# A change to a kernel

A Trainium2 kernel in Tile for eight cores. Each change is traced through the code before it is run; then its result is given, and at the end why.

## The inputs

From the reference program:

~~~python
kernel_name = 'mk_conv_preact_d1_conv_nchw384_r2_6287c4'
_drawn_inputs = setup_float32
def setup_float32(seed: int=0):
    np.random.seed(seed)
    _w = jnp.asarray
    def _rec_inputs():
        import jax
        import jax.numpy as jnp
        _gk = jax.random.key(0)
        x = -0.0001538 + 1 * jax.random.normal(jax.random.fold_in(_gk, 1), (16, 192, 32, 32), jnp.float32)
        return x
    x = _rec_inputs()
    def _L0_conv_setup():
        import jax, jax.numpy as jnp
        import numpy as np
        DIM = 192
        DIM_HEAD = 32
        NUM_HEAD = DIM // DIM_HEAD
        SCALE = DIM_HEAD ** (-0.5)
        key = jax.random.key(0)
        k1, k2, k3, k4 = jax.random.split(key, 4)
        x = jax.random.normal(k1, (16, DIM, 32, 32), dtype=jnp.float32)
        qkv_w = jax.random.normal(k2, (3 * DIM, DIM), dtype=jnp.float32) * DIM ** (-0.5)
        proj_w = jax.random.normal(k3, (DIM, DIM), dtype=jnp.float32) * DIM ** (-0.5)
        proj_b = jax.random.normal(k4, (DIM,), dtype=jnp.float32) * 0.01
        return {'x': x, 'qkv_w': qkv_w, 'proj_w': proj_w, 'proj_b': proj_b}
    _L0_conv_all = _L0_conv_setup()
    _L0_conv_in = {k: v for k, v in _L0_conv_all.items() if k in ('qkv_w', 'proj_w', 'proj_b')}
    del _L0_conv_all
    return {'x': x, 'L0_conv_qkv_w': _L0_conv_in['qkv_w'], 'L0_conv_proj_w': _L0_conv_in['proj_w'], 'L0_conv_proj_b': _L0_conv_in['proj_b']}
def setup_float32(seed=0):
    import zlib
    import numpy as np
    out = dict(_drawn_inputs(seed))
    spreads = {}
    factors = {'L0_conv_proj_b': 6.007}
    for name, (base, spread) in spreads.items():
        noise = np.random.default_rng([zlib.crc32(name.encode()), seed]).standard_normal(out[name].shape)
        drawn = base * np.exp(spread * noise) if base else spread * noise
        out[name] = jnp.asarray(drawn.astype(out[name].dtype))
    for name, factor in factors.items():
        out[name] = (out[name] * factor).astype(out[name].dtype)
    return out
def setup_inputs():
    return {k: jnp.asarray(v).astype(jnp.bfloat16) for k, v in setup_float32(0).items()}
~~~

## The kernel

This version passes the check below.

~~~python
import numpy as np
import ml_dtypes
from concourse import mybir
from concourse.libnrt import PhysicalAddress, get_dma_mask_from_physical, logical_to_physical_core_id
BF16 = mybir.dt.bfloat16
F32 = mybir.dt.float32
ACT = mybir.ActivationFunctionType
ALU = mybir.AluOpType
AX = mybir.AxisListType
ENG = mybir.EngineType
NB = 2
H = 96
N = 1024
QC = 256
KB = 8
NG = 8
LAG = 3
PAIRED = (3, 5)
UNPAIRED = (0, 1, 6, 7)
ND = 3 * (len(PAIRED) + len(UNPAIRED))
SCALE = 32 ** -0.5
EPS = 1e-5
def input_shard_spec():
    return {"x": (("core_a", "core_b", "hbm"), None, None, None)}
def _constants():
    bf = np.zeros((128, 128 + 96), np.float32)
    bf[:, 0:128] = np.eye(128)
    for j in range(3):
        bf[:, 128 + 42 * j:128 + 42 * j + (10, 10, 12)[j]] = 1.0
    g = np.zeros((128, 2 * 96 + 32), np.float32)
    for p in range(128):
        for c in range(192):
            if c // 6 == p // 4:
                g[p, c] = 1.0 / 6.0
    g[96:128, 192:224] = np.eye(32)
    return np.concatenate([bf.astype(ml_dtypes.bfloat16), g.view(ml_dtypes.bfloat16)], axis=1)
def kernel(tc, ins, outs):
    nc = tc.nc
    x, wqkv, wp, pb = (ins["x"], ins["L0_conv_qkv_w"], ins["L0_conv_proj_w"], ins["L0_conv_proj_b"])
    out = outs[0]
    cst_d = nc.inline_tensor(_constants(), name="cst")
    xv = x.rearrange("b (h p) a w -> b p h (a w)", h=2)
    outv = out.rearrange("(r b) (h p) a w -> b h p r (a w)", b=2, h=2)
    with (
        tc.sbuf_pool(name="const", bufs=1) as cp,
        tc.sbuf_pool(name="big", bufs=1) as bp,
        tc.sbuf_pool(name="work", bufs=2) as wk,
        tc.sbuf_pool(name="ptp", bufs=8) as ptp,
        tc.sbuf_pool(name="psp", bufs=4) as psp,
        tc.psum_pool(name="sps", bufs=2) as sps,
        tc.psum_pool(name="odps", bufs=1) as odps,
        tc.psum_pool(name="otps", bufs=1) as otps,
    ):
        recv = [bp.tile([H, 8, 512], BF16, name=f"recv{g}") for g in range(NG)]
        with tc.collective(
            replica_groups=[list(range(8))], shared_outs=[r[:] for r in recv], sems=NG
        ) as cc:
          with tc.manual_schedule():
            xt = [bp.tile([H, 2, N], BF16, name=f"x{b}") for b in range(NB)]
            wn = cp.tile([H, 6, 192], BF16, name="wn")
            wpn = cp.tile([H, 2, 192], BF16, name="wpn")
            cst = cp.tile([128, 224 + 448], BF16, name="cst_s")
            cbf = cst[:, 0:224]
            cg = cst[:, 224:672].bitcast(F32)
            pbt = cp.tile([H, 2], BF16, name="pbt")
            xs = [bp.tile([128, 1536], BF16, name=f"xs{b}") for b in range(NB)]
            epst = cp.tile([H, 1], F32, name="epst")
            nc.gpsimd.memset(epst[:], EPS)
            zero = cp.tile([128, 512], BF16, name="zero")
            nc.vector.memset(zero[:], 0.0)
            nc.scalar.preload_act_table_set("natural_log_exp_and_others")
            xsv = x.rearrange("b c a w -> b (c a w)").rearrange("b (p f) -> b p f", p=128)
            nc.sync.dma_start(out=xs[0][:], in_=xsv[0])
            nc.scalar.dma_start(out=cst[:], in_=cst_d[:, :])
            nc.sync.dma_start(out=wn[:].rearrange("p k c -> p (k c)"), in_=wqkv.rearrange("(p k) c -> p (k c)", p=H))
            nc.sync.dma_start(out=xt[0][:], in_=xv[0])
            nc.sync.dma_start(out=wpn[:].rearrange("p k c -> p (k c)"), in_=wp.rearrange("(p k) c -> p (k c)", p=H))
            nc.sync.dma_start(out=xs[1][:], in_=xsv[1])
            nc.sync.dma_start(out=xt[1][:], in_=xv[1])
            nc.sync.dma_start(out=pbt[:], in_=pb.rearrange("(k p) -> p k", p=H))
            ident = cbf[:H, 0:96]
            wt = cp.tile([H, 2, 576], BF16, name="wt")
            wpt = cp.tile([H, 2, 192], BF16, name="wpt")
            xn = [bp.tile([H, 2, N], BF16, name=f"xn{b}") for b in range(NB)]
            gstat = [bp.tile([128, 2, 2], F32, name=f"gs{b}") for b in range(NB)]
            bst = [bp.tile([128, 3, 6], F32, name=f"bst{b}") for b in range(NB)]
            def gn_stats(b, c):
                nc.vector.bn_stats(out=bst[b][:, c, :], in_=xs[b][:, c * 512:(c + 1) * 512])
            def gn_aggr(b, n):
                m = gstat[b][:, 0, :]
                nc.vector.bn_aggr(out=m, in_=bst[b][:, 0:n])
                nc.vector.scalar_tensor_tensor(out=m[:, 1:2], in0=m[:, 0:1], scalar=m[:, 0:1], in1=m[:, 1:2],
                                               op0=ALU.mult, op1=ALU.add)
            def gn_sums_act(b):
                junk = wk.tile([128, 2, 512], BF16, name="gnjunk", bufs=1)
                m = gstat[b][:, 1, :]
                nc.scalar.activation(out=junk[:, 0], in_=xs[b][:, 1024:1536], func=ACT.Copy, scale=1.0 / 1024, accum_out=m[:, 0:1])
                nc.scalar.activation(out=junk[:, 1], in_=xs[b][:, 1024:1536], func=ACT.Square, scale=1.0 / 32, accum_out=m[:, 1:2])
            def gn_coeffs(b):
                ps = otps.tile([H, 2, 2], F32, name="oth")
                n = 2 if b == 0 else 1
                for hh in range(2):
                    for k in range(n):
                        nc.tensor.matmul(out=ps[:, hh, :], lhsT=cg[:, hh * 96:hh * 96 + 96],
                                         rhs=gstat[b][:, k, :], start=k == 0, stop=k == n - 1)
                gm = wk.tile([H, 2, 2], F32, name="gm")
                nc.vector.tensor_scalar(out=gm[:], in0=ps[:], scalar1=3.0 / (n + 1), scalar2=None, op0=ALU.mult)
                var = wk.tile([H, 2], F32, name="gnvar")
                for hh in range(2):
                    nc.vector.scalar_tensor_tensor(out=var[:, hh:hh + 1], in0=gm[:, hh, 0:1], scalar=gm[:, hh, 0:1],
                                                   in1=gm[:, hh, 1:2], op0=ALU.mult, op1=ALU.subtract)
                rs = wk.tile([H, 2], F32, name="gnrs")
                nc.vector.tensor_scalar(out=var[:], in0=var[:], scalar1=-1.0, scalar2=0.0, op0=ALU.mult, op1=ALU.max)
                if b == 0:
                    lg = wk.tile([H, 2], F32, name="gnln")
                    nc.scalar.activation(out=lg[:], in_=var[:], func=ACT.Ln, bias=epst[:, 0:1])
                    nc.scalar.activation(out=rs[:], in_=lg[:], func=ACT.Exp, scale=-0.5)
                else:
                    half = wk.tile([H, 2], F32, name="gnhalf")
                    nc.gpsimd.memset(half[:], -0.5)
                    nc.gpsimd.tensor_scalar(out=var[:], in0=var[:], scalar1=EPS, scalar2=None, op0=ALU.add)
                    nc.gpsimd.tensor_tensor(out=rs[:], in0=var[:], in1=half[:], op=ALU.pow)
                nb = wk.tile([H, 2], F32, name="gnnb")
                nc.vector.scalar_tensor_tensor(out=nb[:], in0=gm[:, :, 0], scalar=-1.0, in1=rs[:], op0=ALU.mult, op1=ALU.mult)
                return rs, nb
            def gn_apply(eng, b, hh, rs, nb, c0, c1):
                eng.tensor_scalar(out=xn[b][:, hh, c0:c1], in0=xt[b][:, hh, c0:c1],
                                  scalar1=rs[:, hh:hh + 1], scalar2=nb[:, hh:hh + 1], op0=ALU.mult, op1=ALU.add)
            kt = [[bp.tile([H, 2, QC], BF16, name=f"kt{b}_{c}") for c in range(4)] for b in range(NB)]
            qt = [[bp.tile([H, 2, QC], BF16, name=f"qt{b}_{c}") for c in range(4)] for b in range(NB)]
            vt = [[bp.tile([128, 2, 192], BF16, name=f"vt{b}_{c}") for c in range(4)] for b in range(NB)]
            def qk_mm(ps, b, c, w0):
                for hh in range(2):
                    for ch in range(2):
                        nc.tensor.matmul(out=ps[:, hh * QC:(hh + 1) * QC],
                                         lhsT=wt[:, ch, w0 + hh * 96:w0 + hh * 96 + 96],
                                         rhs=xn[b][:, ch, c * QC:(c + 1) * QC], start=ch == 0, stop=ch == 1)
            def k_item(b, c):
                ps = otps.tile([H, 512], F32, name="oth")
                qk_mm(ps, b, c, 192)
                nc.vector.tensor_copy(out=kt[b][c][:].rearrange("p h q -> p (h q)"), in_=ps[:])
            def q_item(b, c):
                ps = otps.tile([H, 512], F32, name="oth")
                qk_mm(ps, b, c, 0)
                nc.vector.tensor_copy(out=qt[b][c][:].rearrange("p h q -> p (h q)"), in_=ps[:])
            def v_item(b, pr):
                ps = otps.tile([128, 2, 256], F32, name="oth")
                for k in range(2):
                    t0 = (pr * 2 + k) * 128
                    for ch in range(2):
                        nc.tensor.matmul(out=ps[:, k, 0:192], lhsT=xn[b][:, ch, t0:t0 + 128],
                                         rhs=wt[:, ch, 384:576], start=ch == 0, stop=ch == 1)
                nc.vector.tensor_copy(out=vt[b][pr][:], in_=ps[:, :, 0:192])
            def unit(u):
                return u // 32, (u // 8) % 4, u % 8
            s_tiles, p_tiles, ps_tiles, od_tiles, at_tiles = {}, {}, {}, {}, {}
            def qk(u):
                b, c, kb = unit(u)
                st = sps.tile([128, 3, 2, QC], F32, name="sps")
                s_tiles[u] = st
                for hh in range(2):
                    for j in range(3):
                        nc.tensor.matmul(out=st[:, j, hh, :],
                                         lhsT=kt[b][kb // 2][32 * j:32 * j + 32, hh, (kb % 2) * 128:(kb % 2) * 128 + 128],
                                         rhs=qt[b][c][32 * j:32 * j + 32, hh, :], start=True, stop=True)
            def expo(u):
                pt = ptp.tile([128, 3, 2, QC], BF16, name="pt")
                p_tiles[u] = pt
                nc.scalar.activation(out=pt[:].rearrange("p a b c -> p (a b c)"),
                                     in_=s_tiles[u][:].rearrange("p a b c -> p (a b c)"), func=ACT.Exp, scale=SCALE)
            def pair_add(u):
                t = psp.tile([128, 3, 512], BF16, name="psum2")
                ps_tiles[u] = t
                nc.vector.tensor_tensor(out=t[:].rearrange("p a b -> p (a b)"),
                                        in0=p_tiles[u - 1][:].rearrange("p a b c -> p (a b c)"),
                                        in1=p_tiles[u][:].rearrange("p a b c -> p (a b c)"), op=ALU.add)
            dq = []
            dcount = {}
            def av(u):
                b, c, kb = unit(u)
                g = u // 8
                if kb == 0:
                    od_tiles[g] = odps.tile([128, 512], F32, name="od")
                    dcount[g] = 0
                od = od_tiles[g]
                v = vt[b][kb // 2]
                def d_one():
                    if dq:
                        src, j = dq.pop(0)
                        nc.tensor.matmul(out=od[96:128, :], lhsT=cbf[:, 128 + 32 * j:160 + 32 * j], rhs=src(j),
                                         start=dcount[g] == 0, stop=dcount[g] == ND - 1, skip_group_check=True,
                                         tile_position=(0, 96))
                        dcount[g] += 1
                if kb in UNPAIRED:
                    dq.extend((lambda j: p_tiles[u][:, j].rearrange("p a b -> p (a b)"), j) for j in range(3))
                elif kb in PAIRED:
                    dq.extend((lambda j: ps_tiles[u][:, j, :], j) for j in range(3))
                for hh in range(2):
                    for j in range(3):
                        h = hh * 3 + j
                        nc.tensor.matmul(out=od[32 * j:32 * j + 32, hh * QC:(hh + 1) * QC],
                                         lhsT=v[:, kb % 2, 32 * h:32 * h + 32],
                                         rhs=p_tiles[u][:, j, hh, :], start=(kb == 0 and hh == 0),
                                         stop=(kb == 7), skip_group_check=True, tile_position=(0, 32 * j))
                    if hh == 0:
                        d_one()
                if len(dq) > (1 if kb in (2, 4) else 0):
                    d_one()
                if kb in (0, 1, 6) and len(dq) > 1:
                    d_one()
                while kb == 7 and dq:
                    d_one()
            ods_tiles, rt_tiles, rb_tiles = {}, {}, {}
            def od_copy(g):
                t = wk.tile([128, 512], F32, name="ods")
                ods_tiles[g] = t
                nc.vector.tensor_copy(out=t[:], in_=od_tiles[g][:])
            def recip(g):
                tp = otps.tile([128, 4, 32], F32, name="oth")
                for k in range(4):
                    nc.tensor.transpose(out=tp[:, k, :], in_=ods_tiles[g][96:128, k * 128:(k + 1) * 128],
                                        identity=cg[96:128, 192:224])
                rt = wk.tile([128, 4, 3], BF16, name="rt")
                with nc.allow_low_precision(reason="bf16 softmax denominators"):
                    nc.vector.reciprocal(out=rt[:], in_=tp[:, :, 0:30:10])
                re = wk.tile([128, 4, 3, 32], BF16, name="re")
                nc.vector.tensor_copy(out=re[:], in_=rt[:].unsqueeze(3).broadcast_to([128, 4, 3, 32]))
                rt_tiles[g] = re
            def norm(g):
                rb = otps.tile([H, 512], F32, name="oth")
                rt = rt_tiles[g]
                for k in range(4):
                    nc.tensor.matmul(out=rb[:, k * 128:(k + 1) * 128],
                                     lhsT=rt[:, k].rearrange("p a b -> p (a b)"),
                                     rhs=cbf[:, 0:128], start=True, stop=True)
                at = wk.tile([H, 2, QC], BF16, name="at", bufs=3)
                at_tiles[g] = at
                nc.vector.tensor_tensor(out=at[:].rearrange("p h q -> p (h q)"), in0=ods_tiles[g][0:96, :], in1=rb[:], op=ALU.mult)
            def proj(g):
                b, c = g // 4, g % 4
                ps = otps.tile([H, 2, QC], F32, name="oth")
                for oh in range(2):
                    for ih in range(2):
                        nc.tensor.matmul(out=ps[:, oh, :], lhsT=wpt[:, ih, oh * 96:oh * 96 + 96],
                                         rhs=at_tiles[g][:, ih, :], start=ih == 0, stop=ih == 1)
                y = bp.tile([H, 2, QC], BF16, name=f"y{g}")
                for oh in range(2):
                    nc.vector.scalar_tensor_tensor(out=y[:, oh, :], in0=ps[:, oh, :], scalar=pbt[:, oh:oh + 1],
                                                   in1=xt[b][:, oh, c * QC:(c + 1) * QC], op0=ALU.add, op1=ALU.add)
                return y
            def send(g, y):
                b, c = g // 4, g % 4
                yf = y[:].rearrange("p h q -> p (h q)")
                for arm in tc.SwitchCoreId([ENG.Pool, ENG.SP], n=128):
                    base = arm.logical - arm.logical % 8
                    r = arm.logical % 8
                    if r:
                        dst = PhysicalAddress.from_phys(logical_to_physical_core_id(base))
                        cc.remote_dma(recv[g][:, r, :], yf, remote_sem=cc.sems[g], pid=dst.pnc, routing_id=dst.rid,
                                      dma_engine_mask=get_dma_mask_from_physical(arm.pa.phys, dst.phys))
                    else:
                        inc = sum(get_dma_mask_from_physical(logical_to_physical_core_id(base + k), arm.pa.phys).bit_count()
                                  for k in range(1, 8))
                        if g == 0:
                            cc.wait_entry_barrier(synchronizes=[recv[0][:]])
                        for h in range(2):
                            nc.sync.dma_start(out=outv[b, h, :, 0, c * QC:(c + 1) * QC], in_=y[:, h, :])
                        cc.wait_inc(cc.sems[g], inc, acquire=[recv[g][:]])
                        rv = recv[g][:].rearrange("p r (h q) -> p r h q", h=2)
                        for h in range(2):
                            nc.sync.dma_start(out=outv[b, h, :, 1:8, c * QC:(c + 1) * QC], in_=rv[:, 1:8, h, :])
            def copy_w(eng, ch, c0, c1, tp):
                n = (c1 - c0) // 6
                eng(out=wt[:, ch, c0:c1].rearrange("c (p k) -> c p k", k=6),
                    in_=tp[:, ch, 0:576].rearrange("c (k p) -> c p k", k=6)[:, c0 // 6:c1 // 6, :])
            def warm(n):
                for _ in range(n):
                    nc.tensor.matmul(out=wps[:], lhsT=zero[:, 0:128], rhs=zero[:], start=True, stop=True)
            wps = odps.tile([128, 512], F32, name="od")
            warm(6)
            tp = sps.tile([H, 3, 1024], BF16, name="sps")
            gn_stats(0, 0)
            gn_sums_act(0)
            gn_stats(0, 1)
            gn_aggr(0, 2)
            for ch in range(2):
                for k in range(6):
                    nc.tensor.transpose(out=tp[:, ch, k * 96:(k + 1) * 96], in_=wn[:, k, ch * 96:(ch + 1) * 96],
                                        identity=ident)
                copy_w(nc.scalar.copy, ch, 0, 576, tp)
            warm(4)
            rs, nb = gn_coeffs(0)
            warm(4)
            gn_apply(nc.vector, 0, 0, rs, nb, 0, 256)
            nc.scalar.activation(out=xn[0][:, 1, 0:256], in_=xt[0][:, 1, 0:256], func=ACT.Identity, scale=rs[:, 1:2], bias=nb[:, 1:2])
            pk = [sps.tile([H, 512], F32, name="sps") for _ in range(2)]
            qk_mm(pk[0], 0, 0, 192)
            qk_mm(pk[1], 0, 0, 0)
            nc.scalar.copy(out=kt[0][0][:].rearrange("p h q -> p (h q)"), in_=pk[0][:])
            gn_apply(nc.vector, 0, 0, rs, nb, 256, 512)
            nc.vector.tensor_copy(out=qt[0][0][:].rearrange("p h q -> p (h q)"), in_=pk[1][:])
            gn_apply(nc.vector, 0, 1, rs, nb, 256, 512)
            for hh in range(2):
                gn_apply(nc.vector, 0, hh, rs, nb, 512, 1024)
            tp2 = otps.tile([H, 2, 192], BF16, name="oth")
            for k in range(2):
                for ch in range(2):
                    nc.tensor.transpose(out=tp2[:, ch, k * 96:(k + 1) * 96], in_=wpn[:, k, ch * 96:(ch + 1) * 96],
                                        identity=ident)
            for ch in range(2):
                nc.vector.tensor_copy(out=wpt[:, ch, :].rearrange("c (p k) -> c p k", k=2),
                                      in_=tp2[:, ch, :].rearrange("c (k p) -> c p k", k=2))
            items = {}
            def at_period(i, f, *a):
                items.setdefault(i, []).append((f, a))
            for i, it in enumerate([(k_item, 0, 1), (v_item, 0, 0), (k_item, 0, 2), (v_item, 0, 1), (k_item, 0, 3),
                                    (q_item, 0, 1), (v_item, 0, 2), (v_item, 0, 3)]):
                at_period(i, *it)
            at_period(9, q_item, 0, 2)
            at_period(10, q_item, 0, 3)
            for k, i in enumerate((6, 7, 8)):
                at_period(i, gn_stats, 1, k)
            at_period(9, gn_aggr, 1, 3)
            co = {}
            def coeffs1():
                co[1] = gn_coeffs(1)
            def apply1(hh):
                gn_apply(nc.gpsimd, 1, hh, co[1][0], co[1][1], 0, N)
            at_period(13, coeffs1)
            at_period(13, apply1, 0)
            at_period(13, apply1, 1)
            b1 = [(k_item, 1, c) for c in range(4)] + [(q_item, 1, c) for c in range(4)] + [(v_item, 1, c) for c in range(4)]
            for i, it in zip([15, 16, 17, 18, 22, 23, 24, 25, 26, 29, 30, 31], b1):
                at_period(i, *it)
            NU = NG * 8
            qk(0)
            for i in range(NU + LAG + 4):
                if i + 1 < NU:
                    qk(i + 1)
                if i < NU:
                    expo(i)
                    if i % 8 in PAIRED:
                        pair_add(i)
                ua = i - LAG
                if ua >= 8 and ua % 8 == 0:
                    recip(ua // 8 - 1)
                if 0 <= ua < NU:
                    av(ua)
                    if ua % 8 == 7:
                        od_copy(ua // 8)
                if ua >= 8 and ua % 8 == 0:
                    norm(ua // 8 - 1)
                if ua >= 9 and ua % 8 == 1:
                    g = ua // 8 - 1
                    send(g, proj(g))
                for f, a in items.pop(i, []):
                    f(*a)
~~~

## The check

Each version is built for the chip and then run in the instruction-level simulator with its race detector on. The run must end, and the outputs must be finite and agree with the reference within bounds. A version can fail by a data race, a semaphore race, a deadlock, NaN or inf, wrong values, a read of memory that it has not written, or a refusal by the build. The simulator fills memory that was never written with NaN and refuses most reads of bytes that still belong to an earlier tile. Tile gives a tile its slot at its first write; tiles of one tag take their slots in the order in which the code first writes them, while other ready work may be reordered; a deadlock over slots is found when the kernel is built.

## Change 1, to the kernel above

~~~diff
--- before.py
+++ after.py
@@ -15,9 +15,9 @@
 KB = 8
 NG = 8
 LAG = 3
-PAIRED = (3, 5)
-UNPAIRED = (0, 1, 6, 7)
-ND = 3 * (len(PAIRED) + len(UNPAIRED))
+PAIRED = ((1, 3, 5, 7),) * 4 + ((3, 5),) * 4
+UNPAIRED = tuple(tuple(k for k in range(8) if k not in p and k + 1 not in p) for p in PAIRED)
+ND = tuple(3 * (len(p) + len(u)) for p, u in zip(PAIRED, UNPAIRED))
 SCALE = 32 ** -0.5
 EPS = 1e-5
 def input_shard_spec():
@@ -97,14 +97,16 @@
                 nc.scalar.activation(out=junk[:, 0], in_=xs[b][:, 1024:1536], func=ACT.Copy, scale=1.0 / 1024, accum_out=m[:, 0:1])
                 nc.scalar.activation(out=junk[:, 1], in_=xs[b][:, 1024:1536], func=ACT.Square, scale=1.0 / 32, accum_out=m[:, 1:2])
             def gn_coeffs(b):
-                ps = otps.tile([H, 2, 2], F32, name="oth")
+                ps = otps.tile([H, 2, 2, 2], F32, name="oth")
                 n = 2 if b == 0 else 1
                 for hh in range(2):
-                    for k in range(n):
-                        nc.tensor.matmul(out=ps[:, hh, :], lhsT=cg[:, hh * 96:hh * 96 + 96],
-                                         rhs=gstat[b][:, k, :], start=k == 0, stop=k == n - 1)
+                    nc.tensor.matmul(out=ps[:, hh, 0:n, :].rearrange("p n k -> p (n k)"), lhsT=cg[:, hh * 96:hh * 96 + 96],
+                                     rhs=gstat[b][:, 0:n, :].rearrange("p n k -> p (n k)"), start=True, stop=True)
                 gm = wk.tile([H, 2, 2], F32, name="gm")
-                nc.vector.tensor_scalar(out=gm[:], in0=ps[:], scalar1=3.0 / (n + 1), scalar2=None, op0=ALU.mult)
+                if n == 2:
+                    nc.vector.tensor_tensor(out=gm[:], in0=ps[:, :, 0, :], in1=ps[:, :, 1, :], op=ALU.add)
+                else:
+                    nc.vector.tensor_scalar(out=gm[:], in0=ps[:, :, 0, :], scalar1=1.5, scalar2=None, op0=ALU.mult)
                 var = wk.tile([H, 2], F32, name="gnvar")
                 for hh in range(2):
                     nc.vector.scalar_tensor_tensor(out=var[:, hh:hh + 1], in0=gm[:, hh, 0:1], scalar=gm[:, hh, 0:1],
@@ -188,26 +190,22 @@
                     if dq:
                         src, j = dq.pop(0)
                         nc.tensor.matmul(out=od[96:128, :], lhsT=cbf[:, 128 + 32 * j:160 + 32 * j], rhs=src(j),
-                                         start=dcount[g] == 0, stop=dcount[g] == ND - 1, skip_group_check=True,
+                                         start=dcount[g] == 0, stop=dcount[g] == ND[g] - 1, skip_group_check=True,
                                          tile_position=(0, 96))
                         dcount[g] += 1
-                if kb in UNPAIRED:
+                if kb in UNPAIRED[g]:
                     dq.extend((lambda j: p_tiles[u][:, j].rearrange("p a b -> p (a b)"), j) for j in range(3))
-                elif kb in PAIRED:
+                elif kb in PAIRED[g]:
                     dq.extend((lambda j: ps_tiles[u][:, j, :], j) for j in range(3))
                 for hh in range(2):
+                    if hh == 0 or len(dq) > 2:
+                        d_one()
                     for j in range(3):
                         h = hh * 3 + j
                         nc.tensor.matmul(out=od[32 * j:32 * j + 32, hh * QC:(hh + 1) * QC],
                                          lhsT=v[:, kb % 2, 32 * h:32 * h + 32],
                                          rhs=p_tiles[u][:, j, hh, :], start=(kb == 0 and hh == 0),
                                          stop=(kb == 7), skip_group_check=True, tile_position=(0, 32 * j))
-                    if hh == 0:
-                        d_one()
-                if len(dq) > (1 if kb in (2, 4) else 0):
-                    d_one()
-                if kb in (0, 1, 6) and len(dq) > 1:
-                    d_one()
                 while kb == 7 and dq:
                     d_one()
             ods_tiles, rt_tiles, rb_tiles = {}, {}, {}
@@ -277,7 +275,7 @@
                 for _ in range(n):
                     nc.tensor.matmul(out=wps[:], lhsT=zero[:, 0:128], rhs=zero[:], start=True, stop=True)
             wps = odps.tile([128, 512], F32, name="od")
-            warm(6)
+            warm(9)
             tp = sps.tile([H, 3, 1024], BF16, name="sps")
             gn_stats(0, 0)
             gn_sums_act(0)
@@ -287,10 +285,10 @@
                 for k in range(6):
                     nc.tensor.transpose(out=tp[:, ch, k * 96:(k + 1) * 96], in_=wn[:, k, ch * 96:(ch + 1) * 96],
                                         identity=ident)
-                copy_w(nc.scalar.copy, ch, 0, 576, tp)
-            warm(4)
+            for ch in range(2):
+                copy_w(nc.scalar.copy, ch, 0, 384, tp)
             rs, nb = gn_coeffs(0)
-            warm(4)
+            warm(7)
             gn_apply(nc.vector, 0, 0, rs, nb, 0, 256)
             nc.scalar.activation(out=xn[0][:, 1, 0:256], in_=xt[0][:, 1, 0:256], func=ACT.Identity, scale=rs[:, 1:2], bias=nb[:, 1:2])
             pk = [sps.tile([H, 512], F32, name="sps") for _ in range(2)]
@@ -302,6 +300,8 @@
             gn_apply(nc.vector, 0, 1, rs, nb, 256, 512)
             for hh in range(2):
                 gn_apply(nc.vector, 0, hh, rs, nb, 512, 1024)
+            for ch in range(2):
+                copy_w(nc.vector.tensor_copy, ch, 384, 576, tp)
             tp2 = otps.tile([H, 2, 192], BF16, name="oth")
             for k in range(2):
                 for ch in range(2):
@@ -313,45 +313,49 @@
             items = {}
             def at_period(i, f, *a):
                 items.setdefault(i, []).append((f, a))
-            for i, it in enumerate([(k_item, 0, 1), (v_item, 0, 0), (k_item, 0, 2), (v_item, 0, 1), (k_item, 0, 3),
-                                    (q_item, 0, 1), (v_item, 0, 2), (v_item, 0, 3)]):
+            for i, it in ((0, (k_item, 0, 1)), (1, (k_item, 0, 2)), (2, (v_item, 0, 0)), (3, (k_item, 0, 3)),
+                          (5, (v_item, 0, 1)), (6, (q_item, 0, 1)), (7, (v_item, 0, 2)), (9, (v_item, 0, 3)),
+                          (10, (q_item, 0, 2)), (15, (q_item, 0, 3))):
                 at_period(i, *it)
-            at_period(9, q_item, 0, 2)
-            at_period(10, q_item, 0, 3)
-            for k, i in enumerate((6, 7, 8)):
-                at_period(i, gn_stats, 1, k)
-            at_period(9, gn_aggr, 1, 3)
+            for k in range(3):
+                at_period(4 + k, gn_stats, 1, k)
+            at_period(7, gn_aggr, 1, 3)
             co = {}
             def coeffs1():
                 co[1] = gn_coeffs(1)
             def apply1(hh):
                 gn_apply(nc.gpsimd, 1, hh, co[1][0], co[1][1], 0, N)
-            at_period(13, coeffs1)
-            at_period(13, apply1, 0)
-            at_period(13, apply1, 1)
-            b1 = [(k_item, 1, c) for c in range(4)] + [(q_item, 1, c) for c in range(4)] + [(v_item, 1, c) for c in range(4)]
-            for i, it in zip([15, 16, 17, 18, 22, 23, 24, 25, 26, 29, 30, 31], b1):
+            at_period(8, coeffs1)
+            at_period(8, apply1, 0)
+            at_period(8, apply1, 1)
+            for i, it in ((16, (k_item, 1, 0)), (17, (q_item, 1, 0)), (18, (k_item, 1, 1)), (22, (k_item, 1, 2)),
+                          (23, (k_item, 1, 3)), (24, (v_item, 1, 0)), (25, (v_item, 1, 1)), (26, (q_item, 1, 1)),
+                          (30, (v_item, 1, 2)), (31, (v_item, 1, 3)), (33, (q_item, 1, 2)), (34, (q_item, 1, 3))):
                 at_period(i, *it)
             NU = NG * 8
+            avs = {i: [i - 4, i - 3] for i in range(4, NU - 1, 2)}
+            avs.update({NU - 1: [NU - 4], NU: [NU - 3, NU - 2], NU + 1: [NU - 1]})
             qk(0)
-            for i in range(NU + LAG + 4):
+            for i in range(NU + 2):
                 if i + 1 < NU:
                     qk(i + 1)
                 if i < NU:
                     expo(i)
-                    if i % 8 in PAIRED:
+                    if i % 8 in PAIRED[i // 8]:
                         pair_add(i)
-                ua = i - LAG
-                if ua >= 8 and ua % 8 == 0:
-                    recip(ua // 8 - 1)
-                if 0 <= ua < NU:
-                    av(ua)
-                    if ua % 8 == 7:
-                        od_copy(ua // 8)
-                if ua >= 8 and ua % 8 == 0:
-                    norm(ua // 8 - 1)
-                if ua >= 9 and ua % 8 == 1:
-                    g = ua // 8 - 1
+                if i < NU and i >= 8 and i % 8 == 3:
+                    recip(i // 8 - 1)
+                if i < NU and i >= 8 and i % 8 == 5:
+                    g = i // 8 - 1
                     send(g, proj(g))
+                for u in avs.get(i, []):
+                    av(u)
+                    if u % 8 == 7:
+                        od_copy(u // 8)
+                if i < NU and i >= 8 and i % 8 == 4:
+                    norm(i // 8 - 1)
                 for f, a in items.pop(i, []):
                     f(*a)
+            recip(NG - 1)
+            norm(NG - 1)
+            send(NG - 1, proj(NG - 1))
~~~

### Trace

1. Hunks in diff order.
 - Constants: `PAIRED`, `UNPAIRED`, `ND` become per-group tuples.
 - `gn_coeffs`: `ps` grows to [96,2,2,2] F32 on tag "oth"; one matmul per `hh`; for n=2 a `tensor_tensor` adds two slices of `ps`.
 - `av`: indexed by `g`; the d matmuls move ahead of each `hh` triple.
 - Start-up: `warm` counts change. `copy_w` on ScalarE covers columns 0:384 of `wt`; columns 384:576 move to VectorE, later, still reading `tp` (tag "sps").
 - Items: the periods of k, q, v, stats, coeffs and apply change.
 - Main loop: table `avs`; recip, norm and send move; the last group moves to a tail.

2. Tuples. For groups 0–3, (1,3,5,7) leaves every k either paired or followed by a paired one, so `UNPAIRED` is empty and ND=12. For groups 4–7, (3,5) leaves 0,1,6,7, so ND=18. Each kb is then counted once in the denominators.

3. Does the d queue issue exactly ND matmuls? Groups 0–3, queue length after each kb: kb0 0; kb1 +3, one pop, `len(dq) > 2` false, 2; kb2 1; kb3 4, pops at both `hh`, 2; kb4 1; kb5 2; kb6 1; kb7 4, two pops, then the `while` drains 2. Total 12. Groups 4–7: 2, 3, 2, 3, 2, 3, 4, then 7 drained at kb7; total 18. `start=dcount[g] == 0` and the stop index match. The d output is quadrant 96–127, while the value outputs are quadrants 0–95; the Trainium skill makes a start clear only the bank × written quadrants, so moving d earlier leaves the value sums alone.

4. `avs`: i=4 gives 0,1; i=6 gives 2,3; i=62 gives 58,59; then 63→60, 64→61,62, 65→63. `range(NU + 2)` reaches 65, so all 64 units run once. recip(0) is at i=11, after av(7) and `od_copy(0)` at i=10. Group 1's first `od` write is at i=12, after that copy. recip(6) at 59, norm(6) at 60 and send(6) at 61; the tail handles group 7 after `od_copy(7)` at 65.

5. `pt` has 8 buffers. `expo(u+8)` needs a free slot; av(u) is at u+3 or u+4, and a queued source is used at most two units later (u=1 by kb3, i=6, before expo(9)). `psp` has 4: pair_add(9) reuses the tile of u=1, last read at i=6. Each reader precedes the reuse in the code.

6. Producers before consumers, batch 0: qk(2) is issued at i=1, k_item(0,1) at 0; qk(4) at 3, item at 1; qk(6) at 5, item at 3; qk(8) at 7, q at 6; qk(16) at 15, q at 10; qk(24) at 23, q at 15. av(0) at 4, v at 2; av(2) at 6, v at 5; av(4) at 8, v at 7; av(6) at 10, v at 9. Batch 1: qk(32) at 31 has k at 16 and q at 17; k at 18, 22, 23; q at 26, 33, 34 precede qk(40), qk(48), qk(56). v at 24, 25, 30, 31 precede i=36. Stats at 4–6, aggregate at 7, coefficients and apply at 8, before 16. All are written first.

7. `gn_coeffs` matmuls: for n=2, `ps[:, hh, 0:2, :]` is four contiguous columns and the rhs is four. Each is complete in one instruction, so the second start in the bank only clears bits and keeps the data. Unwritten columns for n=1 are not read.

8. `nc.vector.tensor_tensor(out=gm[:], in0=ps[:, :, 0, :], in1=ps[:, :, 1, :]` has both inputs in PSUM. The Trainium skill's PSUM page says VectorE may take at most one tensor input from PSUM and reads the second as zeros without an error. Then `gm` loses the third 512-column part of each partition: mean and mean square come out at about 2/3, so `rs` grows by about 1.22 for batch 0. This breaks an operand rule; a builder check would refuse it, and otherwise the values change. Whether the builder tests it is not shown.

9. Start-up slots. "sps" has two buffers of [128,3,2,256] F32, 6 KiB or three banks each; with `odps` and `otps` at one bank each, all eight banks are used. No third slot exists.
 First writes in order: `tp` (transposes) takes slot A; `pk[0]` (`qk_mm(pk[0], ...)`) takes slot B; `pk[1]` (`qk_mm(pk[1], 0, 0, 0)`) needs a third tile, so A or B must be released.

10. Who still reads A? Earlier, both `copy_w(nc.scalar.copy, ch, 0, 576, tp)` ended the use of `tp` before `pk`. Now `copy_w(nc.vector.tensor_copy, ch, 384, 576, tp)` also reads it, and it is written after `nc.vector.tensor_copy(out=qt[0][0]..., in_=pk[1][:])`. So A is released only after that later VectorE read.

11. Could slot B serve `pk[1]`? `pk[0]` is released by `nc.scalar.copy(out=kt[0][0]...)`, which waits on ScalarE work and the `pk[0]` matmuls, none of which needs `pk[1]`. If slots are handed to whichever is free, B could serve and the cycle would not form there. The next question is what then follows.

12. With `pk[1]` in B: its consumer copy to `qt[0][0]` runs on VectorE, then `copy_w` releases A, then qk(0) takes a slot. No cycle under free-slot allocation. With a strict rotation A, B, A, `pk[1]` waits on A; A waits on `copy_w`; `copy_w` stands behind the `qt[0][0]` copy on VectorE; that copy waits on `pk[1]`, a cycle unless VectorE work is reordered, and this is inside `tc.manual_schedule()`. Tile allocates from a pool of free slots, so step 10's release order alone does not force the cycle. In code order `kt[0][0]`'s copy comes after `qk_mm(pk[1])`, but it sits on ScalarE and can be taken while PE waits, if ready work on other engines may proceed.

13. `copy_w` index ranges: 384//6=64 to 96 gives 32×6=192 columns, matching `wt[:, ch, 384:576]`; 0:384 gives 64×6. v_item(0,0) at i=2 is the first reader of 384:576, after the copy. The tail's send keeps the same waits and semaphores.

14. Weighing. The two-PSUM-input add in step 8 is executed on every schedule and contradicts a stated operand rule; no line closes it. The slot cycle of steps 9–12 needs rotation or strict code order in the manual schedule. In strict code order neither A nor B has been released when `pk[1]` is first written, since the readers of both stand later in the code; the hand-placed schedule makes this the likelier reading, and the cycle is found at build. The forecast is a deadlock over the "sps" slots, with the PSUM add as the second likeliest failure.

Verdict before the run: it deadlocks (chance of passing: 23 in 100).

### Result

The version was refused by the build.

~~~text
AssertionError: tensor_tensor: in0 and in1 cannot both be in PSUM; an instruction reads at most one non-scalar input from PSUM (copy one to SBUF first)
~~~

## Trying a fix

Step 8 found this fault. The message's in0 and in1 are `ps[:, :, 0, :]` and `ps[:, :, 1, :]`, both slices of the PSUM tile "oth". One summand must reach SBUF first; copying it into `gm` keeps the change's merged matmuls.

~~~diff
--- before.py
+++ after.py
@@ -105,5 +105,6 @@
                 gm = wk.tile([H, 2, 2], F32, name="gm")
                 if n == 2:
-                    nc.vector.tensor_tensor(out=gm[:], in0=ps[:, :, 0, :], in1=ps[:, :, 1, :], op=ALU.add)
+                    nc.vector.tensor_copy(out=gm[:], in_=ps[:, :, 0, :])
+                    nc.vector.tensor_tensor(out=gm[:], in0=gm[:], in1=ps[:, :, 1, :], op=ALU.add)
                 else:
                     nc.vector.tensor_scalar(out=gm[:], in0=ps[:, :, 0, :], scalar1=1.5, scalar2=None, op0=ALU.mult)
~~~

The add now reads SBUF `gm` and one PSUM slice, and its sum equals the old two-matmul accumulation at scale 1. No tile or PSUM bank is added. The main risk is the hidden slot question of steps 9 to 12: `pk[1]` can take the slot of `pk[0]` once ScalarE has copied it, unless allocation follows strict code order or rotates. A pass is somewhat likelier than that deadlock. Chance of passing: 64 in 100.

The patched version passed the check.

The run confirms that the build accepts the copy and the add, that the values stay within bounds, and that no "sps" deadlock was hidden; the patched version was not run on a chip. The patch cures the fault, keeps the merged matmuls and costs one more VectorE instruction for batch 0. "One summand must reach SBUF first" is too strong: accumulating matmuls in PSUM, as before the change, also avoid the pair.

## Why change 1 failed

The deciding rule is the limit of one non-scalar PSUM input per instruction, which the Trainium skill's PSUM page also gives for VectorE. Before the change, matmuls with `start=k == 0` accumulated the two terms inside PSUM, and `tensor_scalar` then read `ps` as its one tensor input.

On a chip. The build refuses this version, so no program exists and nothing reaches a chip.

The trace in hindsight. Step 8 found the fault and left open only whether the builder tests it; step 14 went wrong in ranking it second. It put first a deadlock over "sps" on the claim that "In strict code order neither A nor B has been released". That assumes `pk[1]` blocks the readers of `pk[0]`. Steps 11 and 12 had already shown another way: `nc.scalar.copy(out=kt[0][0]...` runs on ScalarE and needs only `pk[0]`, so its slot can free for `pk[1]`, whose VectorE copy then lets `copy_w` free `tp`. The patched version keeps these lines and passes the build, so no deadlock forms there.

Step 14 itself says that the two-PSUM-input add "is executed on every schedule and contradicts a stated operand rule". That fault should have come first, whereas the cycle rested on an assumed rotation or strict code order.

Step 5's "u+3 or u+4" is also inexact: units 62 and 63 run at u+2, at i=64 and i=65, with no consequence.

To carry over. When a change makes an instruction read PSUM, for instance a VectorE add in place of PSUM accumulation, count its non-scalar inputs that lie in PSUM, whether they are slices of one tile or of two; more than one is refused. Rank such an operand fault above a slot cycle that needs an unproven allocation order.
